# Transformer layer with distance-based attention weights and a quantised feed-forward

A Trainium2 kernel in raw Bass, and a series of changes to it. Each change is traced through the code, then its result is given.

The kernel splits the tokens into 16 groups of 512 and runs 32 attention steps per group, one for each of 4 head groups and 8 key tiles. In a step the tensor engine puts distances into PSUM. The vector engine multiplies them by a bound in the four-slot ring `U` if the unit's flag in `a.opens` is open, the scalar engine applies `Ln` and `Exp`, and the tensor engine multiplies the result by the values into bank 6. The projection of later groups and the finishing of earlier ones are cut into numbered slots that run between the steps and share PSUM bank 7. Semaphores such as `m_rdy`, `freed`, `exp_done` and `pv_done` count steps across engines, and `open_rdy` counts groups whose flags are known. Groups 0 and 1 are projected, for the most part ahead of the loop, by `first_vector` and its counterparts.

## The inputs

The reference program's inputs, by name, type and shape:

~~~text
L0_attn_x: float32 [8, 1024, 256]
L0_attn_W_q: float32 [256, 256]
L0_attn_W_k: float32 [256, 256]
L0_attn_W_v: float32 [256, 256]
L0_attn_W_o: float32 [256, 256]
L0_attn_log_c: float32 []
L0_attn_beta: float32 []
L0_attn_attention_bias: float32 []
L0_ffn_kernel: bfloat16 [256, 256]
L0_ffn_input_scale: float32 [1]
L0_ffn_kernel_scale: float32 [1]
L0_ffn_bias: bfloat16 [256]
~~~

## The kernel

This version passes the check below. Parts that the changes do not touch are left out, as marked.

~~~python
import math
from contextlib import ExitStack
import concourse.bass as bass
from concourse import mybir
ALU = mybir.AluOpType
ACT = mybir.ActivationFunctionType
AX = mybir.AxisListType
F32 = mybir.dt.float32
BF16 = mybir.dt.bfloat16
I32 = mybir.dt.int32
P = 128
ACT_SET = "natural_log_exp_and_others"
EPS = 1e-5
U_EXACT = 500.0
A_FLOOR = 1e-8
THETA_MAX = 14.4
EXPONENT_MAX = 60.0
B, S, D = 8, 1024, 256
H, DH = 16, 16
HG, HPG = 4, 4
GT = 4
GTOK = GT * P
NG = B * S // GTOK
KT = S // P
RD = 18
RU = 19
HB = 32
NS = 16
VW = DH + NS
PW = 2 * DH + NS
STEPS = HG * KT
N = NG * STEPS
UNIT = 4
RING = 4
FLT_MAX = 3.4028234e38
BOTH = 2
EARLY = 4
PROJECT_SLOTS = 37
FINISH_SLOTS = 35
PROJECT_USES = {("X", 0): (4, BOTH), ("X", 1): (5, BOTH),
                ("M", 0): (7, BOTH), ("M", 1): (8, BOTH), ("M", 2): (9, BOTH), ("M", 3): (11, BOTH),
                ("M", 4): (12, BOTH), ("M", 5): (13, BOTH), ("M", 6): (15, BOTH), ("M", 7): (16, BOTH),
                ("R", 0): (25, BOTH), ("R", 1): (26, 0), ("A", 0): (26, 1), ("R", 2): (27, BOTH),
                ("R", 3): (28, BOTH), ("R", 4): (29, BOTH), ("R", 5): (31, BOTH),
                ("R", 6): (32, 0), ("A", 1): (32, 1), ("R", 7): (33, BOTH)}
TOLD = 12
FINISH_USES = {("T", 0): (13, BOTH), ("T", 1): (14, BOTH), ("W", 0): (15, BOTH), ("W", 1): (16, BOTH),
               ("W", 2): (17, BOTH), ("W", 3): (19, BOTH),
               ("Q", 0): (30, BOTH), ("Y", 0): (31, 0), ("Y", 1): (31, 1)}
BARE = (6,)
SHORT_SLOTS = {20: (20, 21, 22), 21: (23, 24), 22: (25,), 23: (26, 27), 24: (28, 29), 25: (30,), 26: (), 27: (31, 32), 28: (33,),
               29: (34,), 30: (), 31: ()}
SUM_STEPS = 10
FIRST_USES = {("A", 0): (2, 0), ("R", 4): (2, 0), ("A", 1): (2, 0), ("R", 5): (3, BOTH), ("R", 6): (6, BOTH),
              ("R", 7): (14, BOTH), ("R", 0): (17, BOTH), ("R", 1): (19, BOTH), ("R", 2): (20, BOTH),
              ("R", 3): (21, BOTH)}
SECOND_USES = dict(PROJECT_USES)
SECOND_USES.update({("M", 2): (9, BOTH), ("M", 3): (11, BOTH),
                    ("R", 0): (25, BOTH), ("R", 1): (27, 0), ("R", 2): (27, 1), ("R", 3): (28, 0), ("R", 4): (28, 1),
                    ("R", 5): (29, 0), ("A", 0): (29, 1), ("R", 6): (30, 0), ("A", 1): (30, 1), ("R", 7): (31, BOTH)})
FIRST_FILLS = ([("X", 0, 0, 6), ("X", 0, 1, 7)] + [("M", 0, i, (2, 3, 4, 5, 6, 7, 2, 3)[i]) for i in range(8)]
               + [("X", 1, 0, 4), ("X", 1, 1, 5)] + [("M", 1, i, (6, 7, 2, 3, 4, 5, 6, 7)[i]) for i in range(8)]
               + [("R", 0, 4, 4), ("R", 0, 0, 5)]
               + [("R", 0, i, bank) for i, bank in ((5, 6), (1, 7), (6, 6), (2, 7), (7, 6), (3, 7))])
FIRST_PLACE = {(kind, n, i): j for j, (kind, n, i, bank) in enumerate(FIRST_FILLS)}
# ... lines 66 to 74 left out
    def mark(self, ins):
        ins.then_inc(self.sem, 1)
        self.n += 1
    def settle(self):
        self.eng.wait_ge(self.sem, self.start + self.n)
def quantise_e4m3fn(v, steps, values, spare, spare2, out):
# ... lines 81 to 83 left out
    steps(v.tensor_tensor(out, spare2, spare, ALU.subtract))
def hold(eng, passed):
    eng.sem_inc(passed, 1)
def _sb(nc, ctx, name, shape, dt=F32):
    return ctx.enter_context(nc.sbuf_tensor(name, shape, dt))
def _sem(nc, ctx, name):
    return ctx.enter_context(nc.semaphore(name))
def setup_stage(nc, ctx, g, scratch, kraw, kval, ktmp, ktmp2):
# ... lines 92 to 101 left out
    def sync(sp):
        for k, w in enumerate((g.W_q, g.W_k, g.W_v, g.W_o)):
            sp.dma_start(wraw[:, k], w.rearrange("(c p) d -> p c d", p=P)).then_inc(w_in, 16)
        for k, a in enumerate((g.log_c, g.beta, g.attention_bias, g.input_scale, g.kernel_scale)):
            sp.dma_start(srow[0:1, k:k + 1], a.rearrange("(a n) -> a n", a=1)).then_inc(s_in, 16)
        sp.dma_start(brow, g.ffn_bias.rearrange("(a n) -> a n", a=1)).then_inc(s_in, 16)
    def sync_kernel(sp):
        sp.dma_start(kraw, g.ffn_w.rearrange("(c p) d -> p c d", p=P)).then_inc(k_in, 16)
    def pool_first(pool):
        step = Steps(pool, g_steps, 0)
        step.mark(pool.memset(g.ident[:, :], 0.0))
        step.mark(pool.memset(g.ident_b[:, :], 0.0))
        step.mark(pool.memset(g.sel[:, :], 0.0))
        pool.memset(ones_r, 1.0).then_inc(consts, 1)
        pool.memset(ones_rb, 1.0).then_inc(consts, 1)
        step.settle()
        for m in (g.ident, g.ident_b):
            pool.affine_select(out=m[:, :], in_=m[:, :], compare_op=ALU.not_equal, fill=1.0, base=0,
                               pattern=[[-1, P]], channel_multiplier=1).then_inc(consts, 1)
        for h in range(HPG):
            step(pool.affine_select(out=g.sel[:, :], in_=g.sel[:, :], compare_op=ALU.not_equal, fill=1.0,
                                    base=-(HB * h + RU - 1), pattern=[[0, P]], channel_multiplier=1))
# ... lines 124 to 140 left out
    def scalar_constants(act):
# ... lines 142 to 152 left out
        act.activation(g.EAB, t[:, 18:19], ACT.Exp).then_inc(to_dve, 1)
    def vector(v):
        step = Steps(v, v_steps, 0)
        v.wait_ge(sc_ps, 2)
        step(v.tensor_copy(t[:, 0:5], g.ps[:, 0, 0:5]))
        step.mark(v.tensor_copy(g.bias_b[:, :], g.ps[:, 1, 0:D]))
        step(v.tensor_scalar(t[:, 20:22], t[:, 0:2], -1.0, None, ALU.mult))
        v.tensor_tensor(t[:, 6:8], t[:, 0:2], t[:, 20:22], ALU.min).then_inc(to_act, 1)
        step(v.tensor_scalar(t[:, 22:24], t[:, 0:2], 0.0, None, ALU.max))
        v.wait_ge(to_dve, 2)
        v.tensor_tensor(g.sc[:, 0:2], t[:, 22:24], t[:, 10:12], ALU.add).then_inc(to_act, 1)
        v.wait_ge(to_act, 2)
        v.wait_ge(to_dve, 4)
        step(v.reciprocal(t[:, 24:25], t[:, 13:14]))
        step(v.tensor_scalar(t[:, 25:26], t[:, 24:25], g.C_SP, t[:, 13:14], ALU.mult, ALU.add))
        step(v.tensor_scalar(g.SQC, t[:, 25:26], 0.5, None, ALU.mult))
        step(v.reciprocal(g.ISQC, g.SQC))
        step(v.tensor_scalar(g.NEGB, g.C_BP, g.ISQC, -1.0, ALU.mult, ALU.mult))
        step(v.tensor_scalar(g.M2SC, g.SQC, -2.0, None, ALU.mult))
        step(v.tensor_scalar(t[:, 19:20], t[:, 2:3], -1.0, None, ALU.mult))
        step(v.tensor_tensor(t[:, 18:19], t[:, 19:20], t[:, 19:20], ALU.subtract))
        step(v.tensor_scalar(t[:, 14:15], g.ISQC, -EPS, None, ALU.add))
        v.tensor_scalar(t[:, 15:16], t[:, 14:15], g.SQC, None, ALU.mult).then_inc(to_act, 1)
        v.wait_ge(to_dve, 7)
        step(v.tensor_tensor(t[:, 26:27], t[:, 16:17], t[:, 17:18], ALU.subtract))
        step(v.tensor_scalar(g.ZS, t[:, 26:27], g.ISQC, 0.5, ALU.mult, ALU.mult))
        step(v.reciprocal(g.INV_SIN, t[:, 3:4]))
        step(v.reciprocal(g.INV_SK, t[:, 4:5]))
        step(v.tensor_scalar(g.S_OUT, t[:, 3:4], t[:, 4:5], None, ALU.mult))
        v.sem_inc(const_rdy, 1)
        own["v"] = step.n
# ... lines 184 to 190 left out
    def await_constants(eng):
        eng.wait_ge(const_rdy, 1)
# ... lines 193 to 201 left out
SEED = 1597463007.0
# ... lines 203 to 216 left out
    def after(self, key):
        return self.place[key] + 1
# ... lines 219 to 225 left out
def project_stage(nc, ctx, g, a, uses):
# ... lines 227 to 255 left out
    OWN = {0: 9, 1: 10, 9: 2, 12: 2, 15: 2, 17: 3, 18: 7, 19: 3, 21: 2, 22: 4, 23: 5, 24: 4}
    PER = sum(OWN.values())
    def pool_zero(pool, setup):
        step = Steps(pool, zeroed, 0)
        pool.wait_ge(xn_rdy, 1)
        step(pool.memset(rows[:, :, :, :, DH:], 0.0))
        step(pool.memset(a.vals[:, :, :, :, DH:VW], 0.0))
        step(pool.memset(rows[:, 0, :, :, 16:17], 1.0))
        step(pool.memset(rows[:, 1, :, :, 17:18], -1.0))
        setup.await_eab(pool)
        for kt in range(KT):
            for half in range(2):
                ones = a.vals[half * 64:half * 64 + 64, :, kt, :, DH + 2 * kt + half]
                step(pool.tensor_scalar(ones, ones, g.EAB[half * 64:half * 64 + 64], None, ALU.add))
        assert step.n == ZEROED
    ZEROED = 4 + NS
    def sync(sp, n, k):
# ... lines 273 to 275 left out
        if k == 36:
# ... lines 277 to 288 left out
            sp.wait_ge(rows_rdy, 2 * n + 2)
            sp.dma_start(g.rk_d[b, :, :, kts], a.rk[:, b % 2, :, kts]).then_inc(a.stored, 16)
    def first_sync(sp, which):
        if which == 0:
# ... lines 293 to 298 left out
    def fill(pe, n, key, bank, part=None):
# ... lines 300 to 314 left out
        elif i == 0:
            pe.wait_ge(amax_rdy, n + 1)
            ins = pe.transpose(bank[0:2 * H, 0:P], amax[:, :], g.ident[:, :])
        else:
# ... lines 319 to 335 left out
    def first_tensor(pe, j):
# ... lines 337 to 340 left out
        if emptied:
            pe.wait_ge(p_copied, max(emptied))
        if kind == "X":
            pe.wait_ge(xn_rdy, n + 1)
# ... lines 345 to 373 left out
    def copy(v, n, key):
# ... lines 375 to 388 left out
        elif kind == "R":
            qk, hg = i // HG, i % HG
            if i == 0 and n >= 3:
                v.wait_ge(a.pv_done, STEPS * (n - 2))
                v.wait_ge(a.stored, 64 * n)
            if qk == 0:
# ... lines 395 to 397 left out
        elif i == 0:
            v.tensor_reduce(amax_r[:, :], bank[0:2 * H, 0:P], AX.X, ALU.max).then_inc(amax_r_rdy, 1)
            if n:
                v.wait_ge(amax_r_rdy, n + 1)
                v.sem_inc(a.b7_copied, 1)
        else:
# ... lines 404 to 406 left out
            if n:
                v.sem_inc(a.b7_copied, 1)
            for j, (uq, uk) in enumerate(pairs):
                step.mark(v.tensor_tensor(prod[:, j, :], amx[:, uq, 0:H], amx[:, uk, H:], ALU.mult))
            step.settle()
            for j, (uq, uk) in enumerate(pairs):
                step.mark(v.tensor_reduce(prod[:, j, 0:HG], prod[:, j, :].rearrange("p (g h) -> p g h", g=HG), AX.X,
                                          ALU.max))
            step.settle()
            for j, (uq, uk) in enumerate(pairs):
                o = ((2 * b + uq) * 2 + uk) * HG
                step.mark(v.tensor_scalar(a.opens[:, o:o + HG], prod[:, j, 0:HG], EPS, None, ALU.is_gt))
            step.settle()
            assert step.n == (4 if u == 0 else 10)
            v.sem_inc(a.open_rdy, 1)
    def scalar(act, n, k):
        if k == 21:
            act.wait_ge(n_rdy, n + 1)
            act.activation(e[:, :, :], nrm[:, :, :], ACT.Exp, scale=g.M2SC).then_inc(e_rdy, 1)
    def first_vector(v, n, step):
        for t in range(GT):
            v.wait_ge(squared, GT * n + t + 1)
            v.tensor_reduce(ss[:, t, :], squares(t).rearrange("p (h d) -> p h d", d=DH), AX.X, ALU.add).then_inc(
                reduced, 1)
        v.wait_ge(reduced, GT * n + GT)
        step(v.tensor_scalar(ss[:, :, :], ss[:, :, :], EPS * EPS, None, ALU.max))
        for k in (18, 19, 35):
            if k == 35 and n == 0:
                v.wait_ge(zeroed, ZEROED)
            vector(v, n, k, step)
        for k in (21, 22, 23):
            vector(v, n, k, step)
        if n == 1:
            v.wait_ge(p_filled, len(FIRST_FILLS))
        vector(v, n, 24, step)
        v.tensor_reduce(amax[:, :], a4[:, :, :].rearrange("p t h -> p h t"), AX.X, ALU.max).then_inc(amax_rdy, 1)
        scale_rows(v, n, (1, 0) if n == 0 else (1,))
    def scale_rows(v, n, which):
        for qk in which:
            v.tensor_tensor(rows[:, qk, :, :, 0:DH], qkv_of(n)[:, :, qk * H:(qk + 1) * H, :],
                            f[:, :, qk * H:(qk + 1) * H].unsqueeze(3).broadcast_to([P, GT, H, DH]),
                            ALU.mult).then_inc(rows_rdy, 1)
    def vector(v, n, k, first=None):
        b, u = n // 2, n % 2
        step = first or Steps(v, d_steps, PER * (n - 2) + sum(count for slot, count in OWN.items() if slot < k))
        xt, qkv = x_of(n), qkv_of(n)
        yqk, ssqk = y[:, :, 0:2 * H], ss[:, :, 0:2 * H]
        if k == 0:
            if n == 1:
                v.wait_ge(x1_in, 16)
            else:
                v.wait_ge(x_in, 16 * max(n, 1))
            for t in range(GT):
                step.mark(v.bn_stats(stats[:, t, :], xt[:, t, :]))
# ... lines 461 to 487 left out
        if k == (31 if n == 2 else 35):
# ... lines 489 to 491 left out
            if b >= 2:
                v.wait_ge(a.pv_done, 2 * STEPS * (b - 1))
                v.wait_ge(a.stored, 64 * n)
            for odd in range(2):
# ... lines 496 to 503 left out
        if k == 22:
            step.mark(v.tensor_scalar(tn[:, :, :], e[:, :, :], -1.0, 1.0, ALU.mult, ALU.add))
            step(v.tensor_tensor(a4[:, :, :], e[:, :, :], rp[:, :, :], ALU.mult))
            step.mark(v.tensor_tensor(tn[:, :, :], tn[:, :, :], rp[:, :, :], ALU.mult))
            step(v.tensor_tensor(a4[:, :, :], a4[:, :, :], rp[:, :, :], ALU.mult))
        if k == 23:
            step.mark(v.tensor_scalar(a4[:, :, :], a4[:, :, :], 4.0, A_FLOOR, ALU.mult, ALU.max))
            step.mark(v.tensor_tensor(tt[:, :, :], tn[:, :, :], tn[:, :, :], ALU.mult))
            step.mark(v.tensor_tensor(f[:, :, 0:H], tn[:, :, 0:H], yqk[:, :, 0:H], ALU.mult))
            step(v.scalar_tensor_tensor(f[:, :, H:], tn[:, :, H:], 2.0, yqk[:, :, H:], ALU.mult, ALU.mult))
            step(v.reciprocal(rp[:, :, :], a4[:, :, :]))
        if k == 24:
            if n >= 4:
                v.wait_ge(a.stored, 64 * n)
            step.mark(v.tensor_copy(rows[:, 0, :, :, 17], tt[:, :, 0:H]))
            step.mark(v.tensor_copy(rows[:, 0, :, :, 18], rp[:, :, 0:H]))
            step.mark(v.tensor_copy(a.rk[:, b % 2, :, u * GT:(u + 1) * GT], rp[:, :, H:].rearrange("p t h -> p h t")))
            step.mark(v.tensor_scalar(rows[:, 1, :, :, 16], tt[:, :, H:], -1.0, None, ALU.mult))
            if n >= 2:
                scale_rows(v, n, (0,))
        if k == 25:
            v.tensor_reduce(amax[:, :], a4[:, :, :].rearrange("p t h -> p h t"), AX.X, ALU.max).then_inc(amax_rdy, 1)
            scale_rows(v, n, (1,))
        assert first or k in (31, 35) or step.n == OWN.get(k, 0), (k, step.n)
    p = Shared()
    p.pool_zero, p.sync, p.tensor, p.copy, p.scalar, p.vector = pool_zero, sync, tensor, copy, scalar, vector
    p.first_sync, p.first_tensor, p.first_largest, p.await_largest = first_sync, first_tensor, first_largest, await_largest
    p.first_scalar, p.first_vector, p.p_steps, p.scale_rows = first_scalar, first_vector, p_steps, scale_rows
    p.v_rdy, p.p_copied = v_rdy, p_copied
    return p
def finish_stage(nc, ctx, g, prefix, on, b7_filled, b7_copied, uses):
# ... lines 535 to 545 left out
    xqT, yb = xb[:, :, :].rearrange("p t d -> p (t d)").rearrange("p (c n) -> p c n", c=2), xq
    vf, sp1, sp2 = xt[:, :, :].rearrange("p t d -> p (t d)"), sq[:, :, :, :].rearrange("p t h d -> p (t h d)"), \
        ocT[:, :, :].rearrange("p c n -> p (c n)")
    (f_in, oc_rdy, xq_rdy, yb_rdy, res_rdy, res_out, steps_v) = (_sem(nc, ctx, prefix + n) for n in (
        "in", "oc", "xq", "yb", "res", "out", "steps_v"))
    psb = g.ps[:, 7, :].bitcast(BF16)
    OWN = {3: 1, 4: 2, 6: 11, 15: 1, 16: 1, 17: 1, 19: 1, 21: 5, 22: 10, 23: 4, 24: 2, 25: 2, 27: 2, 33: 1}
    PER = sum(OWN.values())
    def sync(sp, n, k):
        if k == 2:
            if n >= 1:
                sp.wait_ge(steps_v, PER * (n - 1) + sum(count for slot, count in OWN.items() if slot <= 27))
            sp.dma_start(xt[:, :, :], g.x_g[n]).then_inc(f_in, 16)
        if k == 34:
# ... lines 560 to 610 left out
    def vector(v, n, k, on_rdy=None):
# ... lines 612 to 616 left out
        if k == 4:
            step(v.tensor_reduce(ss[:, :, :], sq[:, :, :, :], AX.X, ALU.add))
            step(v.tensor_scalar(ss[:, :, :], ss[:, :, :], EPS * EPS, None, ALU.max))
        if k == 6:
            root_guess(v, step, ss[:, :, :], y[:, :, :])
            newton(v, step, ss[:, :, :], y[:, :, :], y2[:, :, :], 3)
            step(v.tensor_scalar(y[:, :, :], y[:, :, :], g.ZS, 1.0, ALU.mult, ALU.min))
        if k == 7:
            v.tensor_tensor(scaled[:, :, :, :].rearrange("p t h d -> p (t h) d"),
                            on[:, :, :, :].rearrange("p t h d -> p (t h) d"),
                            y[:, :, :].rearrange("p t h -> p (t h)").unsqueeze(2).broadcast_to([P, GT * H, DH]),
                            ALU.mult).then_inc(oc_rdy, 1)
        if k in (15, 16, 17, 19):
            t = {15: 0, 16: 1, 17: 2, 19: 3}[k]
            v.wait_ge(b7_copied, uses.after(("W", n, t)))
            step.mark(v.bn_stats(stats[:, t, :], x1[:, t, :]))
        if k == 21:
            step.settle()
            for t in range(GT):
                step.mark(v.bn_aggr(mv[:, t, :], stats[:, t, :]))
            step.settle()
            step(v.tensor_scalar(veps[:, :], mv[:, :, 1], EPS, None, ALU.add))
        if k == 22:
            root_guess(v, step, veps[:, :], rstd[:, :])
# ... lines 641 to 668 left out
    LAST_OWN = {27: 1, 28: 2, 29: 7, 30: 4}
    LAST = NG - 1
# ... lines 671 to 699 left out
    def last_tensor(pe, keep_busy, flag_sum):
# ... lines 701 to 706 left out
        turn(0, (0, 0))
        keep_busy(5, 11)
        pe.wait_ge(l_scaled, 2)
        turn(1, (1, 7))
# ... lines 711 to 713 left out
            for dc in range(2):
                ins = pe.matmul(g.ps[:, 2 + t, 0:D], ocT[:, dc, t * P:(t + 1) * P], g.woT[:, dc, :],
                                start=dc == 0, stop=dc == 1)
            ins.then_inc(l_filled, 1)
        flag_sum(pe)
        pe.wait_ge(l_act, 2)
        keep_busy(1, 19)
        pe.wait_ge(xq_rdy, NG)
        for dc in range(2):
            turned = g.ps[:, 6 + dc, :].bitcast(BF16)
            for t in range(GT):
                ins = pe.transpose(turned[:, t * P:(t + 1) * P],
                                   xq[:, t, dc * P:(dc + 1) * P], g.ident_b[:, :])
# ... lines 727 to 794 left out
def emit_layer(nc, g):
    with ExitStack() as ctx:
# ... lines 797 to 801 left out
        a.vals = sb("vals", [P, 2, KT, H // 2, PW])
        a.rk = sb("rk", [P, 2, H, KT])
        a.opens = sb("opens", [1, NG * 2 * HG], I32)
        rqb = sb("rqb", [P, HPG, GTOK])
        U = sb("U", [P, RING, HPG, GTOK])
        OTs = sb("OTs", [P, GTOK])
        den = sb("den", [P, GT * HPG])
        on = sb("on", [P, GT, H, DH])
        cm = sb("cm", [P, NG * HG])
        past, red, ones_c = sb("past", [P, 1]), sb("red", [P, 2]), sb("ones_c", [P, 1])
        names = ("d_rdy", "freed", "exp_done", "pv_done", "ot_done", "on_done", "open_rdy", "b7_filled",
                 "b7_copied", "stored", "m_rdy", "past_rdy", "sum_steps", "max_steps",
                 "flag_ps", "ln_open", "rqb_in")
        (d_rdy, freed, exp_done, a.pv_done, ot_done, on_done, a.open_rdy, a.b7_filled, a.b7_copied,
         a.stored, m_rdy, past_rdy, sum_steps, max_steps, flag_ps, ln_open, rqb_in) = (
            _sem(nc, ctx, "at_" + n) for n in names)
        passed_v, passed_act = (_sem(nc, ctx, "at_passed_" + n) for n in ("v", "act"))
        pv_done = a.pv_done
        LAST = NG - 1
        def in_step(G, s, half):
            found = []
            if s % KT == SUM_STEPS % KT and half == 0:
                x = HG * G + (s - SUM_STEPS) // KT
                if 0 <= x < NG * HG and G < NG:
                    found.append(("S", x // HG, x % HG))
            found += [(kind, n, i) for n, k in finished(G, s) for kind, i in at(FINISH_USES, k, half)]
            found += [(kind, n, i) for n, k in projected(G, s) for kind, i in at(project_uses(n), k, half)]
            if G == 0:
                found += [(kind, 1, i) for kind, i in at(FIRST_USES, s, half)]
            return found
# ... lines 832 to 855 left out
        QUERY_STEP, KERNEL_STEP = 3, 12
        def split(n):
            return n // STEPS, (n % STEPS) // KT, n % KT
        def banks(n):
            return (2 if n % 2 else 0), 1
        def place(n, h):
            return (h + 2) % HPG if n % 2 else h
        def chunk(n):
            return g.ps[:, 2 * (n % 2):2 * (n % 2) + 4, :].rearrange("p b n -> p (b n)")
        def opened(n):
            G, hg, kt = split(n)
            return (G * 2 + kt // UNIT) * HG + hg
        def flags_of(n):
            G, hg, kt = split(n)
            return max(G, 2 * (G // 2) + kt // UNIT) + 1
# ... lines 871 to 874 left out
        with nc.Block() as block:
            @block.sync
            def _(sp):
                def load_rq(x):
                    G, hg = x // HG, x % HG
                    b, u = G // 2, G % 2
                    if hg == 0:
                        sp.wait_ge(a.stored, 64 * (G + 1))
                    if x:
                        sp.wait_ge(m_rdy, KT * x)
                        sp.wait_ge(rqb_in, 16 * x)
                    rq = g.q_d[b, RU - 1::HB, hg, u * GTOK:(u + 1) * GTOK]
                    sp.dma_start(rqb[:, :, :], rq.unsqueeze(0).broadcast_to([P, HPG, GTOK])).then_inc(rqb_in, 16)
                project.first_sync(sp, 0)
                setup.sync(sp)
                project.first_sync(sp, 1)
                setup.sync_kernel(sp)
                project.first_sync(sp, 2)
                project.sync(sp, 0, 36)
                load_rq(0)
                for n in range(N):
                    G, s = n // STEPS, n % STEPS
                    if n % KT == UNIT and n + KT < N:
                        load_rq(n // KT + 1)
                    if n == 21:
                        project.sync(sp, 1, 36)
                    if n == N - 3:
                        finish.sync(sp, LAST, 2)
                    for m, k in finished(G, s):
                        finish.sync(sp, m, k)
                    for m, k in projected(G, s):
                        project.sync(sp, m, k)
                finish.last_sync(sp, await_flag)
                sp.wait_ge(a.stored, 64 * NG)
            @block.gpsimd
            def _(pool):
                setup.pool_first(pool)
                project.pool_zero(pool, setup)
            @block.tensor
            def _(pe):
                def turned(n, i):
                    if n == 0:
                        pe.wait_ge(project.p_copied, FIRST_PLACE["R", n, i] + 1)
                    else:
                        pe.wait_ge(a.b7_copied, uses.after(("R", n, i)))
                def distances(n, second):
                    if n >= N:
                        return
                    G, hg, kt = split(n)
                    b, pair = G // 2, banks(n)[second]
                    if not second:
                        turned(G, hg)
                        turned(2 * b + kt // 4, HG + hg)
                    if second and n >= 1:
                        pe.wait_ge(freed, n)
# ... lines 930 to 937 left out
                def values(n):
                    G, hg, kt = split(n)
                    b = G // 2
                    pe.wait_ge(exp_done, n + 1)
                    pe.wait_ge(project.v_rdy, 2 * (2 * b + kt // 4 + 1))
                    if n == 0:
                        pe.wait_ge(project.p_copied, FIRST_PLACE["R", 0, 7] + 1)
                    if kt == 0 and n >= KT:
                        pe.wait_ge(ot_done, n // KT)
                    for h in range(HPG):
                        ins = pe.matmul(g.ps[HB * h:HB * h + VW, 6, :], a.vals[:, b % 2, kt, (hg * HPG + h) // 2, DH * (h % 2):DH * (h % 2) + VW],
                                        U[:, n % RING, place(n, h), :], start=kt == 0, stop=kt == KT - 1)
                    ins.then_inc(pv_done, 1)
                def turn_sums(G, hg):
                    x = HG * G + hg
# ... lines 953 to 957 left out
                def use(kind, n, i, part=None):
# ... lines 959 to 962 left out
                    else:
                        project.tensor(pe, n, (kind, i), part)
                def keep_busy(used):
                    pe.wait_ge(a.b7_copied, used)
                    pe.matmul(g.ps[:, 7, 0:D], g.ident[:, :], g.woT[:, 0, :], start=True, stop=True)
# ... lines 968 to 1014 left out
                def flag_sum(pe):
                    pe.wait_ge(max_steps, 4)
                    pe.matmul(g.ps[0:1, 0, 0:1], red[:, 0:1], ones_c[:, :], start=True, stop=True).then_inc(flag_ps, 1)
# ... lines 1018 to 1020 left out
            def _(act):
# ... lines 1022 to 1027 left out
                def other_copies():
                    first_copies("R", 0, (1, 2, 3, 5, 6, 7))
                def log(n, is_open):
                    if is_open:
                        act.wait_ge(freed, n + 1)
                        act.activation(U[:, n % RING], U[:, n % RING], ACT.Ln, scale=-2.0, bias=1.0).then_inc(ln_open, 1)
                    else:
                        act.wait_ge(d_rdy, n + 1)
                        if n >= RING:
                            act.wait_ge(pv_done, n - RING + 1)
                        act.activation(U[:, n % RING].rearrange("p b n -> p (b n)"), chunk(n), ACT.Ln,
                                       scale=-2.0 / EPS, bias=1.0).then_inc(freed, 1)
                def power(n, *logs):
                    for done in logs:
                        act.wait_ge(done, n + 1)
                    act.activation(U[:, n % RING], U[:, n % RING], ACT.Exp, scale=exponent).then_inc(exp_done, 1)
                def unit(n0, is_open):
                    if is_open and n0:
                        power(n0 - 1, freed, ln_open)
                    if is_open and n0 == 0:
                        other_copies()
                        project.scalar(act, 1, 21)
                    for n in range(n0, n0 + UNIT):
                        G, s = n // STEPS, n % STEPS
                        if is_open and n > n0:
                            power(n - 1, ln_open)
                        log(n, is_open)
                        if not is_open and n > n0:
                            power(n - 1, freed)
                        if not is_open and n == 0:
                            other_copies()
                            project.scalar(act, 1, 21)
                        if not is_open and n == n0:
                            if n0:
                                power(n0 - 1, freed, ln_open)
                            act.sem_inc(ln_open, UNIT)
                        for m, k in projected(G, s):
                            project.scalar(act, m, k)
# ... lines 1066 to 1077 left out
                for n0 in range(0, N, UNIT):
                    o = opened(n0)
                    act.wait_ge(a.open_rdy, flags_of(n0))
                    hold(act, passed_act)
                    is_open = act.value_load(a.opens[0:1, o:o + 1], min_val=0, max_val=1)
                    with act.If(is_open > 0):
                        unit(n0, True)
                    with act.Else():
                        unit(n0, False)
                power(N - 1, freed, ln_open)
                finish.last_scalar(act)
                await_flag(act, "scalar")
            @block.vector
            def _(v):
                first = Steps(v, project.p_steps, 0)
                first.mark(v.memset(ones_c[:, :], 1.0))
                is_open = v.alloc_register("is_open")
                def load_flag(n0):
                    o = opened(n0)
                    v.wait_ge(a.open_rdy, flags_of(n0))
                    hold(v, passed_v)
                    v.reg_load(is_open, a.opens[0:1, o:o + 1])
                def bound(n):
                    G, hg, kt = split(n)
                    if n >= RING:
                        v.wait_ge(pv_done, n - RING + 1)
                    for h in range(HPG):
                        ins = v.tensor_scalar(U[:, n % RING, place(n, h), :], rqb[:, h, :],
                                              a.rk[:, (G // 2) % 2, hg * HPG + h, kt:kt + 1],
                                              1.0 / EPS, ALU.mult, ALU.min)
                    ins.then_inc(m_rdy, 1)
                def clamp(n):
                    v.wait_ge(m_rdy, n + 1)
                    v.wait_ge(d_rdy, n + 1)
                    all4 = U[:, n % RING].rearrange("p b n -> p (b n)")
                    v.tensor_tensor(all4, all4, chunk(n), ALU.mult).then_inc(freed, 1)
                def copy_sums(x):
                    v.wait_ge(pv_done, KT * (x + 1))
                    if x >= 1:
                        v.wait_ge(a.b7_filled, uses.after(("S", (x - 1) // HG, (x - 1) % HG)))
                    v.tensor_copy(OTs[:, :], g.ps[:, 6, :]).then_inc(ot_done, 1)
                def normalise(G, hg):
# ... lines 1120 to 1127 left out
                    for odd in range(2):
                        v.tensor_tensor(on[:, :, hg * HPG + odd:(hg + 1) * HPG:2, :],
                                        pairs[:, :, odd * (2 * VW - DH):odd * (2 * VW - DH) + DH].rearrange(
                                            "p (t c) r -> p t c r", t=GT),
                                        den[:, odd::2].rearrange("p (t c) -> p t c", t=GT).unsqueeze(3).broadcast_to(
                                            [P, GT, HPG // 2, DH]), ALU.mult).then_inc(on_done, 1)
                    v.wait_ge(on_done, 2 * x + 2)
                    v.sem_inc(a.b7_copied, 1)
# ... lines 1136 to 1142 left out
                def rest(n):
                    G, s = n // STEPS, n % STEPS
                    for key in in_step(G, s, 0):
                        copy(*key)
                    for key in in_step(G, s, 1):
                        copy(*key)
                    if n % KT == 0 and n >= KT:
                        copy_sums(n // KT - 1)
                    for m, k in finished(G, s):
                        finish.vector(v, m, k)
                    for m, k in projected(G, s):
                        project.vector(v, m, k)
                    if G == LAST:
                        finish.last_early(v, s)
                    if n == QUERY_STEP:
                        project.scale_rows(v, 1, (0,))
                    if n == KERNEL_STEP:
                        setup.vector_kernel(v)
                def unit(n0, products):
                    for n in range(n0, n0 + UNIT):
                        if products:
                            bound(n)
                            clamp(n)
                        if n == n0 + UNIT - 1 and UNIT <= n < N - 1:
                            load_flag(n + 1)
                        if n:
                            rest(n - 1)
                        if n == UNIT - 1:
                            load_flag(n + 1)
                for k in range(3):
                    project.vector(v, 0, k, first)
                setup.vector(v)
                for k in range(3):
                    project.vector(v, 1, k, first)
                project.first_vector(v, 0, first)
                for i in range(2):
                    project.copy(v, 0, ("A", i))
                project.first_vector(v, 1, first)
                load_flag(0)
                for n0 in range(0, N, UNIT):
                    with v.If(v.snap(is_open, min_val=0, max_val=1) > 0):
                        v.wait_ge(rqb_in, 16 * (n0 // KT + 1))
                        unit(n0, True)
                    with v.Else():
                        v.sem_inc(m_rdy, UNIT)
                        unit(n0, False)
                rest(N - 1)
                def largest_weight():
                    v.wait_ge(past_rdy, 1)
                    v.tensor_scalar(red[:, 1:2], g.NEGB, -EXPONENT_MAX / THETA_MAX, None, ALU.is_lt).then_inc(max_steps, 1)
                    v.tensor_reduce(red[:, 0:1], cm[:, :], AX.X, ALU.max).then_inc(max_steps, 1)
                    v.wait_ge(max_steps, 2)
                    v.tensor_scalar(red[:, 0:1], red[:, 0:1], past[:, :], None, ALU.is_gt).then_inc(max_steps, 1)
                    v.wait_ge(max_steps, 3)
                    v.tensor_tensor(red[:, 0:1], red[:, 0:1], red[:, 1:2], ALU.add).then_inc(max_steps, 1)
# ... lines 1198 to 1202 left out
                finish.last_vector(v, largest_weight, general_flag)
                await_flag(v, "vector")
def finish_again(nc, ctx, g):
    b7_filled, b7_copied, o_in = (_sem(nc, ctx, "rf_" + n) for n in ("filled", "copied", "o_in"))
# ... lines 1207 to 1214 left out
    def sync(sp, n):
        if n >= 1:
            sp.wait_ge(finish.oc_rdy, n)
        sp.dma_start(on[:, :, :, :].rearrange("p t h d -> p t (h d)"),
                     g.o_d[n // 2, (n % 2) * GT:(n % 2 + 1) * GT].rearrange("t p f -> p t f")).then_inc(o_in, 16)
        for k in range(FINISH_SLOTS):
            finish.sync(sp, n, k)
    def tensor(pe, n):
        for k in range(FINISH_SLOTS):
            for half in range(2):
                for key in at(FINISH_USES, k, half):
                    finish.tensor(pe, n, key)
    def vector(v, n):
        for k in range(FINISH_SLOTS):
            for half in range(2):
                for key in at(FINISH_USES, k, half):
                    finish.copy(v, n, key)
            finish.vector(v, n, k, (o_in, 16 * (n + 1)))
    return finish, sync, tensor, vector
def emit_general(nc, g):
    with ExitStack() as ctx:
# ... lines 1236 to 1241 left out
        X, Z, T = sb("X", [P, S]), sb("Z", [P, S]), sb("T", [P, S])
        WT = sb("WT", [P, KT, P])
# ... lines 1244 to 1247 left out
        GIN = 16 * 4
# ... lines 1249 to 1266 left out
        with nc.Block() as block:
            @block.sync
            def _(sp):
                def body(b, hg, c, odd, t, n):
                    sp.wait_ge(gout, 16 * (n + 1))
                    hold(sp, passed_sp)
                    sp.dma_start(Qs[0:RU, :], g.q_d[bass.ds(b, 1), bass.ds((c * 2 + odd) * HB, RU), bass.ds(hg, 1),
                                                    bass.ds(t * P, P)].rearrange("a r c s -> (a r) (c s)")).then_inc(gin, 16)
                    sp.dma_start(Ks[0:RU, :], g.k_d[bass.ds(b, 1), bass.ds((c * 2 + odd) * HB, RU), bass.ds(hg, 1), :].rearrange(
                        "a r c s -> (a r) (c s)")).then_inc(gin, 16)
                    sp.dma_start(Vs[:, :, 0:DH], g.v_d[bass.ds(b, 1), :, :, bass.ds((hg * 2 + c) * PW + odd * VW, DH)].rearrange(
                        "a p k d -> (a p) k d")).then_inc(gin, 16)
                    sp.dma_start(Rs[:, :], g.rk_d[bass.ds(b, 1), :, bass.ds((hg * 2 + c) * 2 + odd, 1), :].rearrange(
                        "a p d k -> (a p) (d k)")).then_inc(gin, 16)
                    sp.wait_ge(v_rdy, 8 * n + 8)
                    hold(sp, passed_sp)
                    sp.dma_start(g.o_d[bass.ds(b, 1), bass.ds(t, 1), :, bass.ds(((hg * 2 + c) * 2 + odd) * DH, DH)].rearrange(
                        "a c p d -> (a c p) d"), Og[:, :]).then_inc(gout, 16)
                sp.sem_inc(gout, 16)
                steps(sp, "sync", body, gout, again=again_sync)
            @block.tensor
            def _(pe):
                def body(b, hg, c, odd, t, n):
                    pe.wait_ge(gin, GIN * (n + 1))
                    pe.wait_ge(v_rdy, 8 * n + 1)
                    for half in range(2):
                        ks = slice(half * 512, (half + 1) * 512)
                        pe.matmul(g.ps[:, half, :], Qs[0:RD, :], Ks[0:RD, ks], start=True, stop=True)
                        pe.matmul(g.ps[:, 2 + half, :], ones_s[:, :],
                                  diag[:, 4 * half:4 * half + 4, :].rearrange("p k q -> p (k q)"),
                                  start=True, stop=True)
                    pe.matmul(g.ps[:, 4, 0:1], Qs[0:RU, :], g.sel[0:RU, 0:1], start=True, stop=True).then_inc(p_rdy, 1)
                    pe.wait_ge(a_rdy, 3 * n + 3)
                    for k in range(KT):
                        ins = pe.transpose(g.ps[:, 5 + k // 4, (k % 4) * P:(k % 4 + 1) * P], Z[:, k * P:(k + 1) * P],
                                           g.ident[:, :])
                    ins.then_inc(p_rdy, 1)
                    pe.wait_ge(v_rdy, 8 * n + 7)
                    for k in range(KT):
                        ins = pe.matmul(g.ps[:, 7, 0:DH + 1], WT[:, k, :], Vs[:, k, :], start=k == 0, stop=k == KT - 1)
                    ins.then_inc(p_rdy, 1)
                steps(pe, "tensor", body, again=again_tensor)
            @block.scalar
            def _(act):
                def ahead():
                    act.preload_act_table_set(ACT_SET)
                def body(b, hg, c, odd, t, n):
                    act.wait_ge(v_rdy, 8 * n + 4)
                    act.activation(T[:, :], Z[:, :], ACT.Ln).then_inc(ga, 1)
                    act.wait_ge(ga, n + 1)
                    act.activation(Z[:, :], T[:, :], ACT.Exp, scale=0.5).then_inc(a_rdy, 1)
                    act.wait_ge(v_rdy, 8 * n + 5)
                    act.activation(X[:, :], T[:, :], ACT.Ln).then_inc(a_rdy, 1)
                    act.wait_ge(v_rdy, 8 * n + 6)
                    act.wait_ge(a_rdy, 3 * n + 2)
                    act.activation(Z[:, :], X[:, :], ACT.Exp, scale=g.NEGB, bias=shift[:, :]).then_inc(a_rdy, 1)
                steps(act, "scalar", body, ahead=ahead)
            @block.vector
            def _(v):
# ... lines 1326 to 1331 left out
                def body(b, hg, c, odd, t, n):
# ... lines 1333 to 1343 left out
                    step(v.tensor_scalar(X[:, :], T[:, :], -2.0, 1.0, ALU.mult, ALU.add))
                    v.tensor_scalar(X[:, :], X[:, :], 1.0 + EPS, None, ALU.max).then_inc(v_rdy, 1)
                    v.wait_ge(v_rdy, 8 * n + 3)
                    step(v.tensor_scalar(T[:, :], X[:, :], -1.0, None, ALU.add))
# ... lines 1348 to 1361 left out
def layer_kernel(nc, x, W_q, W_k, W_v, W_o, log_c, beta, attention_bias, ffn_w, input_scale, kernel_scale,
# ... lines 1363 to 1369 left out
    g.q_d = nc.dram_tensor("q_scratch", [B, P, HG, S], F32, kind="Internal").ap()
    g.k_d = nc.dram_tensor("k_scratch", [B, P, HG, S], F32, kind="Internal").ap()
    g.v_d = nc.dram_tensor("v_scratch", [B, P, KT, H // 2 * PW], F32, kind="Internal").ap()
    g.rk_d = nc.dram_tensor("rk_scratch", [B, P, H, KT], F32, kind="Internal").ap()
    g.o_d = nc.dram_tensor("o_scratch", [B, KT, P, D], F32, kind="Internal").ap()
    with ExitStack() as root:
        def sb(name, shape, dt=F32):
            return root.enter_context(nc.sbuf_tensor(name, shape, dt))
# ... lines 1378 to 1385 left out
        g.ps = root.enter_context(nc.psum_tensor("ps", [P, 8, 512], F32))
# ... lines 1387 to 1391 left out
_INS = ["L0_attn_x", "L0_attn_W_q", "L0_attn_W_k", "L0_attn_W_v", "L0_attn_W_o", "L0_attn_log_c", "L0_attn_beta",
        "L0_attn_attention_bias", "L0_ffn_kernel", "L0_ffn_input_scale", "L0_ffn_kernel_scale", "L0_ffn_bias"]
def kernel(**inputs):
# ... lines 1395 to 1399 left out
    for name in _INS:
# ... lines 1401 to 1404 left out
        args.append(nc.dram_tensor(f"in_{name}_dram", a.shape, mybir.dt.from_np(a.dtype), kind="ExternalInput").ap())
    shape = inputs["L0_attn_x"].shape
    args.append(nc.dram_tensor("out_0_dram", shape, F32, kind="ExternalOutput").ap())
# ... lines 1408 to 1411 left out
~~~

## The check

Each version is built for the chip and then run in the instruction-level simulator with its race detector on. The run must end, and the outputs must be finite and agree with the reference within bounds. A version can fail by a data race (a PSUM bank conflict among them), a semaphore race, a deadlock, NaN or inf, wrong values, a read of memory that it has not written, or a refusal by the build. The simulator fills memory that was never written with NaN and refuses most reads of bytes that still belong to an earlier tile.

## Change 1, to the kernel above

~~~diff
--- before.py
+++ after.py
@@ -40,16 +40,18 @@
 PROJECT_USES = {("X", 0): (4, BOTH), ("X", 1): (5, BOTH),
                 ("M", 0): (7, BOTH), ("M", 1): (8, BOTH), ("M", 2): (9, BOTH), ("M", 3): (11, BOTH),
                 ("M", 4): (12, BOTH), ("M", 5): (13, BOTH), ("M", 6): (15, BOTH), ("M", 7): (16, BOTH),
-                ("R", 0): (25, BOTH), ("R", 1): (26, 0), ("A", 0): (26, 1), ("R", 2): (27, BOTH),
-                ("R", 3): (28, BOTH), ("R", 4): (29, BOTH), ("R", 5): (31, BOTH),
-                ("R", 6): (32, 0), ("A", 1): (32, 1), ("R", 7): (33, BOTH)}
+                ("A", 0): (24, 1), ("R", 0): (25, BOTH), ("R", 1): (26, BOTH), ("R", 2): (27, BOTH),
+                ("R", 3): (28, BOTH), ("R", 4): (29, BOTH), ("R", 5): (31, 0), ("A", 1): (31, 1),
+                ("R", 6): (32, BOTH), ("R", 7): (33, BOTH)}
 TOLD = 12
 FINISH_USES = {("T", 0): (13, BOTH), ("T", 1): (14, BOTH), ("W", 0): (15, BOTH), ("W", 1): (16, BOTH),
                ("W", 2): (17, BOTH), ("W", 3): (19, BOTH),
                ("Q", 0): (30, BOTH), ("Y", 0): (31, 0), ("Y", 1): (31, 1)}
 BARE = (6,)
-SHORT_SLOTS = {20: (20, 21, 22), 21: (23, 24), 22: (25,), 23: (26, 27), 24: (28, 29), 25: (30,), 26: (), 27: (31, 32), 28: (33,),
-               29: (34,), 30: (), 31: ()}
+SHORT_SLOTS = {8: (8, 9, 10, 11, 12), 9: (13,), 10: (), 11: (14,), 12: (15,), 13: (16,), 14: (17, 18), 15: (19,), 16: (20, 21),
+               17: (22,),
+               18: (23,), 19: (24,), 20: (25,), 21: (26, 27), 22: (28, 29, 30), 23: (31, 32), 24: (33,), 25: (34,),
+               26: (), 27: (), 28: (), 29: (), 30: (), 31: ()}
 SUM_STEPS = 10
 FIRST_USES = {("A", 0): (2, 0), ("R", 4): (2, 0), ("A", 1): (2, 0), ("R", 5): (3, BOTH), ("R", 6): (6, BOTH),
               ("R", 7): (14, BOTH), ("R", 0): (17, BOTH), ("R", 1): (19, BOTH), ("R", 2): (20, BOTH),
@@ -511,6 +513,7 @@
             step.mark(v.tensor_tensor(tt[:, :, :], tn[:, :, :], tn[:, :, :], ALU.mult))
             step.mark(v.tensor_tensor(f[:, :, 0:H], tn[:, :, 0:H], yqk[:, :, 0:H], ALU.mult))
             step(v.scalar_tensor_tensor(f[:, :, H:], tn[:, :, H:], 2.0, yqk[:, :, H:], ALU.mult, ALU.mult))
+            v.tensor_reduce(amax[:, :], a4[:, :, :].rearrange("p t h -> p h t"), AX.X, ALU.max).then_inc(amax_rdy, 1)
             step(v.reciprocal(rp[:, :, :], a4[:, :, :]))
         if k == 24:
             if n >= 4:
@@ -522,7 +525,6 @@
             if n >= 2:
                 scale_rows(v, n, (0,))
         if k == 25:
-            v.tensor_reduce(amax[:, :], a4[:, :, :].rearrange("p t h -> p h t"), AX.X, ALU.max).then_inc(amax_rdy, 1)
             scale_rows(v, n, (1,))
         assert first or k in (31, 35) or step.n == OWN.get(k, 0), (k, step.n)
     p = Shared()
@@ -549,7 +551,7 @@
     (f_in, oc_rdy, xq_rdy, yb_rdy, res_rdy, res_out, steps_v) = (_sem(nc, ctx, prefix + n) for n in (
         "in", "oc", "xq", "yb", "res", "out", "steps_v"))
     psb = g.ps[:, 7, :].bitcast(BF16)
-    OWN = {3: 1, 4: 2, 6: 11, 15: 1, 16: 1, 17: 1, 19: 1, 21: 5, 22: 10, 23: 4, 24: 2, 25: 2, 27: 2, 33: 1}
+    OWN = {3: 1, 4: 2, 6: 11, 15: 1, 16: 1, 17: 1, 19: 1, 20: 5, 22: 10, 23: 4, 24: 2, 25: 2, 27: 2, 33: 1}
     PER = sum(OWN.values())
     def sync(sp, n, k):
         if k == 2:
@@ -630,7 +632,7 @@
             t = {15: 0, 16: 1, 17: 2, 19: 3}[k]
             v.wait_ge(b7_copied, uses.after(("W", n, t)))
             step.mark(v.bn_stats(stats[:, t, :], x1[:, t, :]))
-        if k == 21:
+        if k == 20:
             step.settle()
             for t in range(GT):
                 step.mark(v.bn_aggr(mv[:, t, :], stats[:, t, :]))
@@ -717,7 +719,7 @@
             ins.then_inc(l_filled, 1)
         flag_sum(pe)
         pe.wait_ge(l_act, 2)
-        keep_busy(1, 19)
+        keep_busy(1, 24)
         pe.wait_ge(xq_rdy, NG)
         for dc in range(2):
             turned = g.ps[:, 6 + dc, :].bitcast(BF16)
@@ -1046,7 +1048,7 @@
                         power(n0 - 1, freed, ln_open)
                     if is_open and n0 == 0:
                         other_copies()
-                        project.scalar(act, 1, 21)
+                        project.scalar(act, 1, 22)
                     for n in range(n0, n0 + UNIT):
                         G, s = n // STEPS, n % STEPS
                         if is_open and n > n0:
~~~

The change moves the `amax` reduction from slot 25 to slot 23, re-slots the `A` and `R` uses, `SHORT_SLOTS` and one finish step, and alters the arguments of one `keep_busy` and one `project.scalar` call. Two things are to be checked: whether `amax` is written and `amax_rdy` raised exactly once per group, and whether the open branch still issues group 1's `Exp` into `e`.

`first_vector` calls `vector(v, n, k, step)` for `k in (21, 22, 23)`, and slot 23 now holds a reduction of `a4` into `amax` with `then_inc(amax_rdy, 1)`. After slot 24, `first_vector` still issues its own reduction into `amax` with its own `then_inc(amax_rdy, 1)`. Groups 2 to 15 raise the semaphore once, groups 0 and 1 twice.

The tensor engine's `fill` does `pe.wait_ge(amax_rdy, n + 1)` and then transposes `amax`. For group 0 the threshold is 1, which slot 23's reduction meets. The second reduction comes behind the reciprocal and slot 24's copies, and no wait of the tensor engine covers it. The transpose reads `amax` while that write is unordered against it: a data race.

The open branch calls `project.scalar(act, 1, 22)`, but `scalar` acts only on `if k == 21:`, so that call issues no `Exp` into `e`. This second fault is met later: the call stands behind `open_rdy` reaching `flags_of(0)`, which is 1, and group 0's `("A", 1)` copy raises that only after the racing transpose.

Verdict: it fails with a data race.

Result: the version failed with a data race.

~~~text
RaceCondition: Single-core race (core 0)
READ(amax) without proper synchronization with prior op WRITE(amax) which is DVE instruction #105, but this READ is only synchronized with DVE instructions through #99.
Prior Instruction I-17720 : DVE TensorReduce out=[dt.float32@amax_set:[[32, 128], [1, 32]]] in=[dt.float32@a4_set:[[128, 128], [1, 32], [32, 4]]] op=AluOpType.max axis=AxisListType.X  update:S[pr_amax]++1
Current Instruction I-656 :  PE Matmult wait:S[pr_amax]>=1 out=[dt.float32@ps_set+3072:[[4096, 32], [1, 128]]] in=[dt.float32@ident_set:[[128, 128], [1, 128]], dt.float32@amax_set:[[32, 128], [1, 32]]] start_tensor_calc=True stop_tensor_calc=True is_transpose=True tile_size=(128, 32) tile_position=(0, 0)  update:S[pr_a_filled]++1
~~~

## Change 2, to the kernel above

~~~diff
--- before.py
+++ after.py
@@ -815,7 +815,7 @@
         (d_rdy, freed, exp_done, a.pv_done, ot_done, on_done, a.open_rdy, a.b7_filled, a.b7_copied,
          a.stored, m_rdy, past_rdy, sum_steps, max_steps, flag_ps, ln_open, rqb_in) = (
             _sem(nc, ctx, "at_" + n) for n in names)
-        passed_v, passed_act = (_sem(nc, ctx, "at_passed_" + n) for n in ("v", "act"))
+        passed_v, passed_act, passed_pool = (_sem(nc, ctx, "at_passed_" + n) for n in ("v", "act", "pool"))
         pv_done = a.pv_done
         LAST = NG - 1
         def in_step(G, s, half):
@@ -910,6 +910,26 @@
             def _(pool):
                 setup.pool_first(pool)
                 project.pool_zero(pool, setup)
+                def bound(n):
+                    G, hg, kt = split(n)
+                    if n >= RING:
+                        pool.wait_ge(pv_done, n - RING + 1)
+                    for h in range(HPG):
+                        ins = pool.tensor_scalar(U[:, n % RING, place(n, h), :], rqb[:, h, :],
+                                                 a.rk[:, (G // 2) % 2, hg * HPG + h, kt:kt + 1],
+                                                 1.0 / EPS, ALU.mult, ALU.min)
+                    ins.then_inc(m_rdy, 1)
+                for n0 in range(0, N, UNIT):
+                    o = opened(n0)
+                    pool.wait_ge(a.open_rdy, flags_of(n0))
+                    hold(pool, passed_pool)
+                    is_open = pool.value_load(a.opens[0:1, o:o + 1], min_val=0, max_val=1)
+                    with pool.If(is_open > 0):
+                        pool.wait_ge(rqb_in, 16 * (n0 // KT + 1))
+                        for n in range(n0, n0 + UNIT):
+                            bound(n)
+                    with pool.Else():
+                        pool.sem_inc(m_rdy, UNIT)
             @block.tensor
             def _(pe):
                 def turned(n, i):
@@ -1097,15 +1117,6 @@
                     v.wait_ge(a.open_rdy, flags_of(n0))
                     hold(v, passed_v)
                     v.reg_load(is_open, a.opens[0:1, o:o + 1])
-                def bound(n):
-                    G, hg, kt = split(n)
-                    if n >= RING:
-                        v.wait_ge(pv_done, n - RING + 1)
-                    for h in range(HPG):
-                        ins = v.tensor_scalar(U[:, n % RING, place(n, h), :], rqb[:, h, :],
-                                              a.rk[:, (G // 2) % 2, hg * HPG + h, kt:kt + 1],
-                                              1.0 / EPS, ALU.mult, ALU.min)
-                    ins.then_inc(m_rdy, 1)
                 def clamp(n):
                     v.wait_ge(m_rdy, n + 1)
                     v.wait_ge(d_rdy, n + 1)
@@ -1161,7 +1172,6 @@
                 def unit(n0, products):
                     for n in range(n0, n0 + UNIT):
                         if products:
-                            bound(n)
                             clamp(n)
                         if n == n0 + UNIT - 1 and UNIT <= n < N - 1:
                             load_flag(n + 1)
@@ -1181,10 +1191,8 @@
                 load_flag(0)
                 for n0 in range(0, N, UNIT):
                     with v.If(v.snap(is_open, min_val=0, max_val=1) > 0):
-                        v.wait_ge(rqb_in, 16 * (n0 // KT + 1))
                         unit(n0, True)
                     with v.Else():
-                        v.sem_inc(m_rdy, UNIT)
                         unit(n0, False)
                 rest(N - 1)
                 def largest_weight():
~~~

The change moves `bound` from the vector engine to GpSimd, which now reads the flags itself and raises `m_rdy` in both branches. Two things are to be checked: whether `a.rk` is complete before GpSimd's `bound` reads it, and whether the closed branch's `pool.sem_inc(m_rdy, UNIT)` lands only after every earlier `bound` has raised `m_rdy`.

`pool.wait_ge(a.open_rdy, flags_of(n0))` asks for the later of the query group and the key group, plus one. The vector engine writes `a.rk` in slot 24, ahead of the `amax` reduction whose transpose feeds the copies that end in `v.sem_inc(a.open_rdy, 1)`. `a.rk` is complete when `bound` reads it.

`bound` raises `m_rdy` when its fourth `tensor_scalar` completes. From there to the next unit's `pool.sem_inc(m_rdy, UNIT)` stand a wait on `open_rdy`, `hold`, `value_load` and the branch; none waits for `m_rdy`. The Trainium skill's PSUM page says that a sequencer instruction waits only until earlier ones are dispatched.

Take an open unit `n0`, past unit 0, followed by a closed one. With `bound(n0+2)` and `bound(n0+3)` still queued, `m_rdy` jumps from n0+2 to n0+6. `clamp(n0+2)` asks for n0+3 and passes, and multiplies heads of `U` that `bound` has not yet written. The late `tensor_scalar` then replaces the product with the bare positive bound, and `Ln` with `scale=-2.0, bias=1.0` receives negative numbers. The scalar engine then writes NaN into `U`.

Verdict: it produces NaN or inf.

Result: the version produced NaN or inf.

~~~text
NonfiniteError: dt.float32@U_set+4096:[[8192, 128], [1, 2048]]_acted has 65536 nan elements, 25%
~~~

## Change 3, to the kernel above

~~~diff
--- before.py
+++ after.py
@@ -815,7 +815,7 @@
         (d_rdy, freed, exp_done, a.pv_done, ot_done, on_done, a.open_rdy, a.b7_filled, a.b7_copied,
          a.stored, m_rdy, past_rdy, sum_steps, max_steps, flag_ps, ln_open, rqb_in) = (
             _sem(nc, ctx, "at_" + n) for n in names)
-        passed_v, passed_act = (_sem(nc, ctx, "at_passed_" + n) for n in ("v", "act"))
+        passed_v, passed_act, passed_pool = (_sem(nc, ctx, "at_passed_" + n) for n in ("v", "act", "pool"))
         pv_done = a.pv_done
         LAST = NG - 1
         def in_step(G, s, half):
@@ -910,6 +910,28 @@
             def _(pool):
                 setup.pool_first(pool)
                 project.pool_zero(pool, setup)
+                def bound(n):
+                    G, hg, kt = split(n)
+                    if n >= RING:
+                        pool.wait_ge(pv_done, n - RING + 1)
+                    for h in range(HPG):
+                        ins = pool.tensor_scalar(U[:, n % RING, place(n, h), :], rqb[:, h, :],
+                                                 a.rk[:, (G // 2) % 2, hg * HPG + h, kt:kt + 1],
+                                                 1.0 / EPS, ALU.mult, ALU.min)
+                    ins.then_inc(m_rdy, 1)
+                for n0 in range(0, N, UNIT):
+                    o = opened(n0)
+                    pool.wait_ge(a.open_rdy, flags_of(n0))
+                    hold(pool, passed_pool)
+                    is_open = pool.value_load(a.opens[0:1, o:o + 1], min_val=0, max_val=1)
+                    with pool.If(is_open > 0):
+                        pool.wait_ge(rqb_in, 16 * (n0 // KT + 1))
+                        for n in range(n0, n0 + UNIT):
+                            bound(n)
+                    with pool.Else():
+                        if n0:
+                            pool.wait_ge(m_rdy, n0)
+                        pool.sem_inc(m_rdy, UNIT)
             @block.tensor
             def _(pe):
                 def turned(n, i):
@@ -1097,15 +1119,6 @@
                     v.wait_ge(a.open_rdy, flags_of(n0))
                     hold(v, passed_v)
                     v.reg_load(is_open, a.opens[0:1, o:o + 1])
-                def bound(n):
-                    G, hg, kt = split(n)
-                    if n >= RING:
-                        v.wait_ge(pv_done, n - RING + 1)
-                    for h in range(HPG):
-                        ins = v.tensor_scalar(U[:, n % RING, place(n, h), :], rqb[:, h, :],
-                                              a.rk[:, (G // 2) % 2, hg * HPG + h, kt:kt + 1],
-                                              1.0 / EPS, ALU.mult, ALU.min)
-                    ins.then_inc(m_rdy, 1)
                 def clamp(n):
                     v.wait_ge(m_rdy, n + 1)
                     v.wait_ge(d_rdy, n + 1)
@@ -1161,7 +1174,6 @@
                 def unit(n0, products):
                     for n in range(n0, n0 + UNIT):
                         if products:
-                            bound(n)
                             clamp(n)
                         if n == n0 + UNIT - 1 and UNIT <= n < N - 1:
                             load_flag(n + 1)
~~~

The change moves `bound` to GpSimd with its own flag loop and a wait on `m_rdy` before the closed branch's increment, leaving the vector engine's outer `If`/`Else` as it was. Two things are to be checked: whether `m_rdy` rises by exactly `UNIT` for each closed unit, and whether `clamp` reads `U` only after GpSimd's `bound` has written it.

An open unit raises `m_rdy` by 4, once per `bound`. A closed unit is raised by `UNIT`, which is 4, in GpSimd's `Else`, and the vector engine's `Else` still holds `v.sem_inc(m_rdy, UNIT)`, so it receives 8.

`load_rq(1)` does `sp.wait_ge(m_rdy, KT * x)` with a threshold of 8, meant as units 0 and 1. After an open unit 0 the count is 4. With unit 1 closed, the next 4 come from GpSimd's `Else` or from the vector engine's. The vector engine's increment waits neither for GpSimd's nor for the sync engine's wait, so either update can release `load_rq(1)`. With unit 0 closed, the two increments of that unit alone reach 8. This is a semaphore race on `m_rdy`.

`clamp(n)` waits for `m_rdy` to reach n+1. One closed unit leaves the count 4 too high, so in a later open unit `n0` it can stand at n0+4 before any of that unit's `bound` calls has run, and `clamp` multiplies what an earlier step left in `U`. With unit 1 the first closed one, those clamps ask for 9 or more, so the wait for 8 is met first.

Verdict: it fails with a semaphore race.

Result: the version failed with a semaphore race.

~~~text
SemaphoreRace: DVE (I-22880) increments semaphore 110:at_m_rdy from 32 to 36 and is not ordered after SP (I-77)'s wait for it >= 8, which can be met by Pool (I-591) (incremented it to 4) and also by this update: on hardware the wait may pass after either.
~~~

## Change 4, to the kernel above

This one passes the check and is taken as given; later changes start from it.

~~~diff
--- before.py
+++ after.py
@@ -815,7 +815,7 @@
         (d_rdy, freed, exp_done, a.pv_done, ot_done, on_done, a.open_rdy, a.b7_filled, a.b7_copied,
          a.stored, m_rdy, past_rdy, sum_steps, max_steps, flag_ps, ln_open, rqb_in) = (
             _sem(nc, ctx, "at_" + n) for n in names)
-        passed_v, passed_act = (_sem(nc, ctx, "at_passed_" + n) for n in ("v", "act"))
+        passed_v, passed_act, passed_pool = (_sem(nc, ctx, "at_passed_" + n) for n in ("v", "act", "pool"))
         pv_done = a.pv_done
         LAST = NG - 1
         def in_step(G, s, half):
~~~

## Change 5, on top of change 4

~~~diff
--- before.py
+++ after.py
@@ -910,6 +910,28 @@
             def _(pool):
                 setup.pool_first(pool)
                 project.pool_zero(pool, setup)
+                def bound(n):
+                    G, hg, kt = split(n)
+                    if n >= RING:
+                        pool.wait_ge(pv_done, n - RING + 1)
+                    for h in range(HPG):
+                        ins = pool.tensor_scalar(U[:, n % RING, place(n, h), :], rqb[:, h, :],
+                                                 a.rk[:, (G // 2) % 2, hg * HPG + h, kt:kt + 1],
+                                                 1.0 / EPS, ALU.mult, ALU.min)
+                    ins.then_inc(m_rdy, 1)
+                for n0 in range(0, N, UNIT):
+                    o = opened(n0)
+                    pool.wait_ge(a.open_rdy, flags_of(n0))
+                    hold(pool, passed_pool)
+                    is_open = pool.value_load(a.opens[0:1, o:o + 1], min_val=0, max_val=1)
+                    with pool.If(is_open > 0):
+                        pool.wait_ge(rqb_in, 16 * (n0 // KT + 1))
+                        for n in range(n0, n0 + UNIT):
+                            bound(n)
+                    with pool.Else():
+                        if n0:
+                            pool.wait_ge(m_rdy, n0)
+                        pool.sem_inc(m_rdy, UNIT)
             @block.tensor
             def _(pe):
                 def turned(n, i):
@@ -1097,15 +1119,6 @@
                     v.wait_ge(a.open_rdy, flags_of(n0))
                     hold(v, passed_v)
                     v.reg_load(is_open, a.opens[0:1, o:o + 1])
-                def bound(n):
-                    G, hg, kt = split(n)
-                    if n >= RING:
-                        v.wait_ge(pv_done, n - RING + 1)
-                    for h in range(HPG):
-                        ins = v.tensor_scalar(U[:, n % RING, place(n, h), :], rqb[:, h, :],
-                                              a.rk[:, (G // 2) % 2, hg * HPG + h, kt:kt + 1],
-                                              1.0 / EPS, ALU.mult, ALU.min)
-                    ins.then_inc(m_rdy, 1)
                 def clamp(n):
                     v.wait_ge(m_rdy, n + 1)
                     v.wait_ge(d_rdy, n + 1)
@@ -1161,7 +1174,6 @@
                 def unit(n0, products):
                     for n in range(n0, n0 + UNIT):
                         if products:
-                            bound(n)
                             clamp(n)
                         if n == n0 + UNIT - 1 and UNIT <= n < N - 1:
                             load_flag(n + 1)
@@ -1181,10 +1193,8 @@
                 load_flag(0)
                 for n0 in range(0, N, UNIT):
                     with v.If(v.snap(is_open, min_val=0, max_val=1) > 0):
-                        v.wait_ge(rqb_in, 16 * (n0 // KT + 1))
                         unit(n0, True)
                     with v.Else():
-                        v.sem_inc(m_rdy, UNIT)
                         unit(n0, False)
                 rest(N - 1)
                 def largest_weight():
~~~

The change moves `bound` and all raising of `m_rdy` from the vector engine to a GpSimd loop that reads the flags and waits on `m_rdy` before a closed unit's increment. Two things are to be checked: whether `m_rdy` counts units in order for `clamp` and `load_rq`, and whether `open_rdy` and `rqb_in` guarantee `a.rk` and `rqb` are complete when GpSimd reads them.

`bound(n)` puts `then_inc(m_rdy, 1)` on its fourth `tensor_scalar`. By the Trainium skill's GPSIMD page, a core starts the next instruction after its share of the last, and an instruction completes when all eight cores have finished, so the increment covers all four heads. An open unit adds 4. A closed unit adds 4 after `pool.wait_ge(m_rdy, n0)`, which needs every one of the n0 earlier increments. The vector engine no longer raises the semaphore.

So `clamp(n)`, waiting for n+1, finds `bound(n)` written, and `load_rq(x)`, waiting for `KT * x`, overwrites `rqb` after its last reader.

`flags_of(n0)` covers the later of the query and key groups. `open_rdy` is raised by the `("A", 1)` copy, behind slot 24's copy into `a.rk` and the `amax` reduction that follows it. `rqb_in` reaching `16 * (n0 // KT + 1)` needs loads 0 to n0 // KT, and the next load cannot add to it early, since it waits for `m_rdy`. `pv_done` reaching `n - RING + 1` frees the ring slot that `bound` writes. The vector engine's later copies over old values of `a.rk` stood behind the last `bound` on them and its `clamp`; that `clamp` stays in place and waits for `m_rdy`, so they still come after GpSimd's read.

Verdict: it passes the check.

Result: the version passed the check.
